# A change to a kernel

A Trainium2 kernel in raw Bass. Each change is traced through the code before it is run; then its result is given, and at the end why.

## The inputs

The reference program's inputs, by name, type and shape:

~~~text
x: float32 [12500, 256]
src: int32 [212500]
dst: int32 [212500]
edge_weight: float32 [212500]
L0_ffn_gamma: float32 [256]
L0_ffn_beta: float32 [256]
L0_ffn_Wr: float32 [256, 8]
L0_ffn_br: float32 [8]
L0_ffn_W1: float32 [8, 256, 512]
L0_ffn_b1: float32 [8, 512]
L0_ffn_W2: float32 [8, 512, 256]
L0_ffn_b2: float32 [8, 256]
~~~

## The kernel

This version passes the check below. Parts that the changes do not touch are left out, as marked.

~~~python
import numpy as np
import concourse.bass as bass
from concourse import mybir
from contextlib import ExitStack
F32 = mybir.dt.float32
F32R = mybir.dt.float32r
BF16 = mybir.dt.bfloat16
I32 = mybir.dt.int32
U32 = mybir.dt.uint32
ALU = mybir.AluOpType
ACT = mybir.ActivationFunctionType
AX = mybir.AxisListType
P = 128
N, D = 12500, 256
NEDGE = 212500
E, H = 8, 512
EPS = 1e-5
KD, KH = D // P, H // P
EROWS, ECOLS = 125, NEDGE // 125
EBLK = -(-ECOLS // P)
# ... lines 21 to 23 left out
ROW0 = 9
PICK = 8
ROUNDS = -(-EBLK * EROWS // PICK)
G = 7
TILES = -(-N // P)
GROUPS = TILES // G
PARTS = ((0, 4), (4, G))
PAIRS = [(s, min(s + 2, G)) for s in range(0, G, 2)]
NP = len(PAIRS)
LAST = N - (TILES - 1) * P
PAIR = 2 * P
NPAIR = (2 * N - E) // PAIR + E
CAP = (TILES + 2) * P
SPARE = 2
TABLE = NPAIR + 7
SLOTS = E * CAP + SPARE * P
META = 4
ROW = D + META
OUT_ROWS = N + PAIR
PIECES = E * KD
EARLY = 8
W2B = 2
BESIDE = GROUPS - 2
LATE = [(2, n) for n in range(BESIDE, PIECES)] + [(1, n) for n in range(EARLY, PIECES)]
LB = 5
ZB = 2
MB = 4
YB = 4
UN = 4
RZ = 3
TAIL = UN + NPAIR % UN
def wait_from(engine, sem, value):
    if not isinstance(value, int) or value > 0:
# ... lines 57 to 67 stand in the diff
PLACE_STEPS = 10
def experts(nc, engine, tile_expert, i):
    _, numbers = nc.values_load_multi_w_load_instructions(
        tile_expert[0:1, bass.ds(UN * i, 8)], engines=(engine.engine,), min_val=0, max_val=E - 1,
        skip_runtime_bounds_check_because="the table is cut off at the last expert")
    return numbers
class Steps:
    def __init__(self, engine, sem, start):
        self.engine, self.sem, self.start, self.n = engine, sem, start, 0
    def did(self, ins):
        ins.then_inc(self.sem, 1)
        self.n += 1
    def wait(self, apart=None):
        self.engine.wait_ge(self.sem, self.start + self.n)
        if apart is not None:
            self.engine.sem_inc(apart, 1)
    def then(self, ins):
        self.did(ins)
        self.wait()
def build(nc, x, src, dst, edge_weight, gamma, beta, Wr, br, W1, b1, W2, b2, out):
    ctx = ExitStack()
    with ctx:
        def sb(name, shape, dt):
            return ctx.enter_context(nc.sbuf_tensor(name, shape, dt))
        def sem(name):
            return ctx.enter_context(nc.semaphore(name))
        slots = nc.dram_tensor("slots", [SLOTS, ROW], F32, kind="Internal").ap()
# ... lines 95 to 100 left out
        onesb = sb("onesb", [P, P], BF16)
        before = sb("before", [P, P], BF16)
        iota_d = sb("iota_d", [P, D], F32)
# ... lines 104 to 135 left out
        n_max = sb("n_max", [1, 1], I32)
        bn6 = sb("bn6", [P, 2, G, 6], F32)
        mv = sb("mv", [P, 2, G, 2], F32)
        var_u = sb("var_u", [P, 2, G], F32)
# ... lines 140 to 163 stand in the diff
        tiles_f = sb("tiles_f", [P, E], F32)
        ends = sb("ends", [P, E], F32)
        jump = sb("jump", [P, E], F32)
# ... lines 167 to 174 stand in the diff
        wadd = sb("wadd", [P, 2], F32)
        b1T = sb("b1T", [P, E * KH], F32)
# ... lines 177 to 203 stand in the diff
        key_raw = raw[0]
# ... lines 205 to 217 stand in the diff
        zin = [sb(f"zin{i}", [P, 2, ROW], F32) for i in range(ZB)]
        xh = [sb(f"xh{i}", [P, KD * PAIR], F32R) for i in range(2)]
        xl = [sb(f"xl{i}", [P, KD * PAIR], F32R) for i in range(2)]
# ... lines 221 to 228 stand in the diff
        dve_passed = sem("dve_passed")
        pool_passed = sem("pool_passed")
        raw_in = [sem(f"raw_in{h}") for h in range(2)]
        small_in = sem("small_in")
# ... lines 233 to 253 left out
        stage2_in = [sem(f"stage2_in{i}") for i in range(W2B)]
        w2_high = sem("w2_high")
        w2_low = sem("w2_low")
        late_in = [sem(f"late_in{i}") for i in range(LB)]
        late_high = sem("late_high")
        late_low = sem("late_low")
        late_read = sem("late_read")
# ... lines 261 to 266 left out
        x_in = [[sem(f"x_in{i}_{h}") for h in range(2)] for i in range(2)]
        x1_out = [sem(f"x1_out{h}") for h in range(2)]
# ... lines 269 to 283 left out
        gap_ready = sem("gap_ready")
        egap_ready = sem("egap_ready")
        chosen_ready = sem("chosen_ready")
# ... lines 287 to 297 stand in the diff
        xh_ready = sem("xh_ready")
        xl_ready = sem("xl_ready")
        meta_step = sem("meta_step")
        yid_ready = sem("yid_ready")
        meta_ready = sem("meta_ready")
# ... lines 303 to 310 left out
        y_ready = sem("y_ready")
        y_out = [[sem(f"y_out{i}_{n}") for n in range(2)] for i in range(YB)]
        x_tiled = x[0:(TILES - 1) * P, :].rearrange("(n p) d -> p n d", p=P)
        out_tiled = out[0:(TILES - 1) * P, :].rearrange("(n p) d -> p n d", p=P)
        def load_edges(engine, a, i):
            rows = a.rearrange("(p c) -> p c", p=EROWS)
            for h, (left, right) in enumerate(EHALF):
                for lo, hi in EPARTS:
                    engine.dma_start(raw[i].bitcast(a.dtype)[lo:hi, left:right], rows[lo:hi, left:right]).then_inc(raw_in[h], 16)
        block = ctx.enter_context(nc.Block())
        @block.sync
        def _(sp):
# ... lines 323 to 328 left out
            def load_x(g, b, h, full=True):
                lo, hi = PARTS[h]
                if full or h == 0:
                    sp.dma_start(xg[b][:, lo:hi, :], x_tiled[:, bass.ds(g * G + lo, hi - lo), :]).then_inc(x_in[b][h], 16)
                else:
                    sp.dma_start(xg[b][:, lo:hi - 1, :], x_tiled[:, g * G + lo:g * G + hi - 1, :]).then_inc(x_in[b][h], 16)
# ... lines 335 to 353 left out
            def load_late(m):
                b, (w, n) = m % LB, LATE[m]
                if m < W2B:
                    sp.wait_ge(w2_low, BESIDE - W2B + m + 1)
                elif m < LB:
                    sp.wait_ge(xT_mm, NP * GROUPS)
                else:
                    sp.wait_ge(late_low, m - LB + 1)
                    if LATE[m - LB][0] == 1:
                        sp.wait_ge(late_read, m - LB - (PIECES - BESIDE) + 1)
                if w == 2:
                    sp.dma_start(late[b].rearrange("p (k d) -> p k d", k=2), piece2(n)).then_inc(late_in[b], 16)
                else:
                    sp.dma_start(late[b], piece1(n)).then_inc(late_in[b], 16)
# ... lines 368 to 371 left out
            sp.wait_ge(block_turned, EBLK)
# ... lines 373 to 383 left out
            turn_over(GROUPS - 3, 1, full=False)
            load_w2(GROUPS - 4)
            turn_over(GROUPS - 2, 0, load=False)
            load_w2(GROUPS - 3)
            for m in range(LB):
                load_late(m)
            lo, hi = PARTS[1]
            sp.wait_ge(g_added, NP * GROUPS)
            sp.dma_start(out_tiled[:, (GROUPS - 1) * G:(GROUPS - 1) * G + lo, :], x1g[:, 0:lo, :]).then_inc(x1_out[0], 16)
            sp.dma_start(out_tiled[:, (GROUPS - 1) * G + lo:TILES - 1, :], x1g[:, lo:G - 1, :]).then_inc(x1_out[1], 16)
# ... lines 394 to 404 stand in the diff
                for h in range(2):
# ... lines 406 to 444 stand in the diff
            pool.wait_ge(s_const, 3)
            pool.affine_select(out=ident[:, :], in_=ident[:, :], compare_op=ALU.not_equal, fill=1.0,
                               base=0, pattern=[[-1, P]], channel_multiplier=1)
            pool.affine_select(out=before[:, :], in_=before[:, :], compare_op=ALU.is_gt, fill=0.0,
                               base=0, pattern=[[1, P]], channel_multiplier=-1)
            pool.memset(ones[:, :], 1.0)
            pool.iota(first_no[:, :], pattern=[[0, 1]], base=1 - ROW0 * ECOLS, channel_multiplier=1, allow_small_or_imprecise_dtypes=True)
# ... lines 452 to 461 left out
            pool.iota(tok[:, :], pattern=[[P, G]], base=0, channel_multiplier=1, allow_small_or_imprecise_dtypes=True).then_inc(s_const, 1)
            def low1(n):
                e, k = n // KD, n % KD
                wait_apart(pool, w1_high, n + 1, pool_passed)
                pool.tensor_tensor(w1l[:, e, k, :], stage[n], w1h[:, e, k, :].bitcast(F32), ALU.subtract).then_inc(w1_low, 1)
            def fetch(r):
                wait_apart(pool, wanted_ready, r + 1, pool_passed)
                for j in range(PICK):
                    pool.indirect_dma_start(pw[:, j:j + 1], None, edge_weight.rearrange("(n a) -> n a", a=1),
                                            bass.IndirectOffsetOnAxis(ap=wanted[:, j:j + 1], axis=0)).then_inc(weights_in, 16)
            fetch(0)
            pool.wait_ge(n_max_ready, 1)
            most = pool.value_load(n_max[0:1, 0:1], min_val=0, max_val=ECT)
            with pool.If(most > PICK):
                with pool.Fori(1, ROUNDS) as r:
# ... lines 477 to 482 stand in the diff
                wait_apart(pool, routed, g + 1, pool_passed)
                for s in range(G):
# ... lines 485 to 493 stand in the diff
                for c in range(YB):
                    if c != u and (c < u or not isinstance(i, int) or i > 0):
                        for n in range(2):
                            wait_apart(pool, y_out[c][n], 16 * (i if c < u else i - 1) + apart, pool_passed)
                wait_apart(pool, yid_ready, j + 1, pool_passed)
                for n in range(2):
                    wait_apart(pool, y_ready, 2 * j + n + 1, pool_passed)
                    pool.indirect_dma_start(out[:, :], bass.IndirectOffsetOnAxis(ap=yid[u % MB][:, n:n + 1], axis=0),
                                            ysb[u % YB][:, n, :], None, compute_op=ALU.add).then_inc(y_out[u % YB][n], 16)
            for h in range(2):
                pool.wait_ge(x1_out[h], 16 * (GROUPS + h))
            pool.wait_ge(filled, 16 * (E + 2))
# ... lines 506 to 509 left out
            with pool.Fori(2, NPAIR // UN) as i:
                for u in range(UN):
                    scatter_add(i, u)
            for u in range(NPAIR % UN):
                scatter_add(NPAIR // UN, u)
# ... lines 515 to 520 stand in the diff
                return bank[b][:, 0:n]
            pe.wait_ge(s_const, 4)
            for i in range(EBLK):
                if i % 7 == 0:
                    pe.wait_ge(keys_ready, i // 7 + 1)
                m = P if i < EBLK - 1 else ELAST
                nc.tensor.transpose(bank[i // 4][0:m, (i % 4) * P:(i % 4) * P + EROWS],
                                    key_raw[:, i * P:i * P + m], ident[0:EROWS, 0:EROWS]).then_inc(block_turned, 1)
            pe.wait_ge(block_out, 4)
            pe.wait_ge(wrg_ready, 1)
            for k in range(KD):
                last = nc.tensor.matmul(bank[6][:, 0:E], betb[:, k, :], wr[:, k, :], start=(k == 0), stop=(k == KD - 1))
            last.then_inc(lbias_mm, 1)
            def bias_columns(out_, w_, n):
                e, k = n // KD, n % KD
                for hb in range(KH):
                    at = E * KH * k + KH * e + hb
                    last = nc.tensor.matmul(out_[:, at:at + 1], w_[:, hb * P:(hb + 1) * P], bet[:, k:k + 1], start=True, stop=True)
                return last
            def bias(lo, hi):
                for n in range(lo, hi):
                    pe.wait_ge(stage_in[n], 16)
                    bias_columns(bank[7][:, 64:], stage[n], n).then_inc(w1_read, 1)
            def late_bias(lo, hi):
                for m in range(lo, hi):
                    if LATE[m][0] == 1:
                        pe.wait_ge(late_in[m % LB], 16 * (m // LB) + 16)
                        bias_columns(bank[6][:, 64:], late[m % LB], LATE[m][1]).then_inc(late_read, 1)
            bias(0, BIAS_FIRST)
            def pick_rows(r):
# ... lines 551 to 553 left out
                for q in range(2):
                    last = nc.tensor.matmul(bank[q], ones[:, :], diag_key[:, 4 * q:4 * q + 4, :].rearrange("p j n -> p (j n)"), start=True, stop=True)
                last.then_inc(rows_ready, 1)
            def product(turn_no, column):
                for j in range(PICK):
                    pe.wait_ge(hot_ready, PICK * turn_no + j + 1)
                    for m in range(KD):
                        last = nc.tensor.matmul(bank[4 + m][:, column:column + D], hot_s[j % 2][:, m * P:(m + 1) * P], hot_d[j % 2],
# ... lines 562 to 577 left out
            def turn(pair, source, target):
                for a, s in enumerate(range(*pair)):
                    for k in range(KD):
                        last = nc.tensor.transpose(target[:, a * D + k * P:a * D + (k + 1) * P], source[:, s, k * P:(k + 1) * P], ident[:, :])
                return last
            def turn_x(g, q):
# ... lines 584 to 586 left out
                turn(PAIRS[q], xn, bank[q % 2]).then_inc(xT_mm, 1)
            def edge_product(g, q):
                pe.wait_ge(xT_ready, NP * g + q + 1)
                wait_from(pe, g_added, used(g, q))
                for a in range(PAIRS[q][1] - PAIRS[q][0]):
                    for k in range(KD):
                        last = nc.tensor.matmul(bank[2 + q % 2][:, a * D:(a + 1) * D], xT[q % 2][:, a * D + k * P:a * D + (k + 1) * P], table[:, k, :],
                                                start=(k == 0), stop=(k == KD - 1))
                last.then_inc(g_ready, 1)
            def turn_z(g, q, b):
                pe.wait_ge(z_ready, G * g + PAIRS[q][1])
                turn(PAIRS[q], zg[b], bank[4 + q % 2]).then_inc(zT_mm, 1)
            def logits(g, q):
                pe.wait_ge(zT_ready, NP * g + q + 1)
                for a, s in enumerate(range(*PAIRS[q])):
                    for k in range(KD):
                        last = nc.tensor.matmul(bank[6][:, s * E:(s + 1) * E], zT[q % 2][:, a * D + k * P:a * D + (k + 1) * P], wrg[:, k, :],
                                                start=(k == 0), stop=(k == KD - 1))
                last.then_inc(logits_ready, 1)
# ... lines 606 to 611 left out
            def group(g, b, x_side=True, z_side=True, older=True):
# ... lines 613 to 616 left out
                    turn_x(g, 2)
                    turn_x(g, 3)
                if older:
                    ranks(g - 2)
# ... lines 621 to 634 stand in the diff
            group(0, 0, z_side=False, older=False)
            group(1, 1, older=False)
            for g in range(2, GROUPS):
                group(g, g % 2)
            group(GROUPS, 0, x_side=False)
# ... lines 640 to 646 stand in the diff
            pe.wait_ge(w2_low, BESIDE)
            pe.wait_ge(late_low, len(LATE))
            def turn_pair(i, u):
                j, b = UN * i + u, u % 2
                pe.wait_ge(z_in[u % ZB], 16 * (UN // ZB) * i + 16 * (u // ZB) + 16)
                wait_from(pe, xl_ready, j - 1)
                for k in range(KD):
                    for n in range(2):
                        last = nc.tensor.transpose(bank[b][:, k * PAIR + n * P:k * PAIR + (n + 1) * P], zin[u % ZB][:, n, k * P:(k + 1) * P], ident[:, :])
                last.then_inc(zx_mm, 1)
            def up(i, u):
# ... lines 658 to 660 left out
                for q in range(2):
                    wait_from(pe, h_ready, 2 * (j - 2) + q + 1 if isinstance(i, int) else 2 * j + q - 3)
                    for m in range(2):
                        hb = 2 * q + m
                        for k in range(KD):
                            for w, xs in ((0, xh), (1, xh), (0, xl)):
                                last = nc.tensor.matmul(bank[2 + 2 * b + q][:, m * PAIR:(m + 1) * PAIR], w1s[b][:, w, k, hb * P:(hb + 1) * P],
                                                        xs[b][:, k * PAIR:(k + 1) * PAIR], start=(k == 0 and w == 0 and xs is xh),
                                                        stop=(k == KD - 1 and xs is xl))
                    last.then_inc(h_mm, 1)
# ... lines 671 to 709 left out
        def _(dve):
# ... lines 711 to 725 left out
            for k in range(KD):
                v.tensor_scalar(wrg[:, k, :], wr[:, k, :], gam[:, k:k + 1], None, ALU.mult)
                last = v.tensor_scalar(betb[:, k, :], ones[:, :], bet[:, k:k + 1], None, ALU.mult)
# ... lines 729 to 795 left out
            def pick_round(r, start, spare=None, second=None):
                first = spare is not None
# ... lines 798 to 885 left out
            def route(g, b, full=True):
                t = Steps(dve, route_step, ROUTE_STEPS * g)
                dve.wait_ge(logits_ready, NP * g + NP)
                t.did(v.tensor_tensor(lg[:, :, :], bank[6][:, 0:G * E].rearrange("p (s e) -> p s e", s=G), over_tiles(lbias[:, :]), ALU.add))
                yield
                for k, l in ((0, lg), (1, lg2)):
                    t.wait()
                    t.did(v.tensor_reduce(best[:, k, :], l[:, :, :], AX.X, ALU.max))
                    yield
                    t.wait()
                    t.did(v.tensor_tensor(tmp8[:, :, :], l[:, :, :], over_experts(best[:, k, :]), ALU.is_equal))
                    yield
                    t.wait()
                    t.did(v.tensor_tensor(tmp8[:, :, :], tmp8[:, :, :], over_tiles(first_e[:, :]), ALU.mult))
                    yield
                    t.wait()
                    t.did(v.tensor_reduce(which[:, k, :], tmp8[:, :, :], AX.X, ALU.max))
                    yield
                    t.wait()
                    t.did(v.tensor_tensor(oh[:, k, :, :], over_tiles(first_e[:, :]), over_experts(which[:, k, :]), ALU.is_equal))
                    yield
                    if k == 0:
                        t.wait()
                        t.did(v.scalar_tensor_tensor(out=lg2[:, :, :], in0=oh[:, 0, :, :], scalar=-3.0e38, in1=lg[:, :, :], op0=ALU.mult, op1=ALU.add))
                        yield
                v.tensor_tensor(gap[:, :], best[:, 1, :], best[:, 0, :], ALU.subtract).then_inc(gap_ready, 1)
                t.wait()
                by_tile = chosen[:, :, 1:G + 1].rearrange("p e s -> p s e")
                t.did(v.tensor_tensor(by_tile, oh[:, 0, :, :], oh[:, 1, :, :], ALU.add))
                if not full:
                    t.did(v.tensor_scalar(rowok[:, :], rowok[:, :], float(LAST), None, ALU.is_lt))
                    t.wait()
                    t.did(v.tensor_scalar(chosen[:, :, G], chosen[:, :, G], rowok[:, :], None, ALU.mult))
                yield
                t.wait(apart=dve_passed)
                v.tensor_tensor_scan(out=earlier[:, :, :].rearrange("p e s -> p (e s)"), data0=running[:, :, :].rearrange("p e s -> p (e s)"),
                                     data1=chosen[:, :, :].rearrange("p e s -> p (e s)"), initial=0.0, op0=ALU.mult, op1=ALU.add).then_inc(chosen_ready, 1)
                yield
                t.did(v.tensor_copy(zg[b][:, :, D], tok[:, :]))
                t.did(v.tensor_scalar(zg[b][:, :, D + 1], which[:, 0, :], -1.0, float(E), ALU.mult, ALU.add))
                t.wait()
                t.did(v.tensor_scalar(tok[:, :], tok[:, :], float(G * P), None, ALU.add))
                assert t.n == ROUTE_STEPS or not full, t.n
                yield
            def place(g, b):
                t = Steps(dve, place_step, PLACE_STEPS * g)
                dve.wait_ge(rank_ready, g + 1)
                t.did(v.tensor_tensor(rank[:, :, :], bank[7][:, 0:G * E].rearrange("p (e s) -> p s e", e=E), over_tiles(base_e[:, :]), ALU.add))
                t.did(v.tensor_copy(chosen[:, :, 0], earlier[:, :, G]))
                dve.wait_ge(egap_ready, g + 1)
                t.did(v.tensor_scalar(esum[:, :], egap[:, :], 1.0, None, ALU.add))
                yield
                t.wait()
                t.did(v.reciprocal(wtop[:, :], esum[:, :]))
                t.did(v.tensor_tensor(tmp8b[:, :, :], oh[:, 0, :, :], rank[:, :, :], ALU.mult))
                yield
                t.wait()
                t.did(v.tensor_copy(zg[b][:, :, D + 2], wtop[:, :]))
                t.did(v.tensor_tensor(wsec[:, :], egap[:, :], wtop[:, :], ALU.mult))
                with nc.allow_low_precision(reason="summed in float32, whole numbers below 2^24"):
                    t.did(v.tensor_reduce(pos[b][:, 0, :], tmp8b[:, :, :], AX.X, ALU.add))
                yield
                t.wait()
                t.did(v.tensor_tensor(zg[b][:, :, D + 3], wsec[:, :], wtop[:, :], ALU.subtract))
                t.did(v.tensor_tensor(tmp8b[:, :, :], oh[:, 1, :, :], rank[:, :, :], ALU.mult))
                yield
                t.wait()
                with nc.allow_low_precision(reason="summed in float32, whole numbers below 2^24"):
                    v.tensor_reduce(pos[b][:, 1, :], tmp8b[:, :, :], AX.X, ALU.add).then_inc(routed, 1)
                assert t.n == PLACE_STEPS, t.n
            def low_late(m):
                (w, n), a = LATE[m], late[m % LB]
                e, k = n // KD, n % KD
                dve.wait_ge(late_high, m + 1)
                if w == 2:
                    v.tensor_tensor(w2l[:, e, 2 * k:2 * k + 2, :], a.rearrange("p (k d) -> p k d", k=2),
                                    w2h[:, e, 2 * k:2 * k + 2, :].bitcast(F32), ALU.subtract).then_inc(late_low, 1)
                else:
                    v.scalar_tensor_tensor(out=w1l[:, e, k, :], in0=a, scalar=gam[:, k:k + 1], in1=w1h[:, e, k, :].bitcast(F32),
                                           op0=ALU.mult, op1=ALU.subtract).then_inc(late_low, 1)
# ... lines 966 to 973 stand in the diff
                    for _ in range(4):
                        fill(scales)
                for _ in places:
                    fill(scales)
                def add(q):
                    lo, hi = PAIRS[q]
                    if not first:
                        for h, part in enumerate(PARTS):
                            if lo == part[0]:
                                dve.wait_ge(x1_out[h], 16 * g)
                        dve.wait_ge(z_ready, G * (g - 1) + hi)
                    dve.wait_ge(g_ready, NP * g + q + 1)
                    v.tensor_tensor(x1g[:, lo:hi, :], bank[2 + q % 2][:, 0:(hi - lo) * D].rearrange("p (s d) -> p s d", d=D),
                                    xg[b][:, lo:hi, :], ALU.add).then_inc(g_added, 1)
# ... lines 988 to 1001 left out
                t.wait(apart=dve_passed)
# ... lines 1003 to 1006 left out
                t.wait()
# ... lines 1008 to 1013 left out
                t.wait()
# ... lines 1015 to 1017 left out
                for _ in router:
# ... lines 1019 to 1022 left out
                if g == GROUPS - 1:
                    low2(g - 2)
            group(0, 0, first=True)
            group(1, 1)
            for g in range(2, GROUPS - 2):
# ... lines 1028 to 1040 stand in the diff
            t.then(v.tensor_copy(cnt[:, :], bank[6][:, 0:E]))
            t.did(v.tensor_tensor(tail_i[:, :], cnt[0:1, :], base_e[0:1, :], ALU.add))
            t.then(v.tensor_scalar(cnt_i[:, :], cnt[:, :], float(PAIR - 1), None, ALU.add))
            t.then(v.tensor_scalar(tiles_i[:, :], cnt_i[:, :], 8, None, ALU.arith_shift_right))
            t.then(v.tensor_copy(tiles_f[:, :], tiles_i[:, :]))
            t.did(v.tensor_tensor_scan(out=ends[:, :], data0=ones[:, 0:E], data1=tiles_f[:, :], initial=0.0, op0=ALU.mult, op1=ALU.add))
            t.did(v.tensor_scalar(jump[:, :], tiles_f[:, :], float(-PAIR), float(CAP), ALU.mult, ALU.add))
            t.then(v.tensor_scalar(tile_row[:, :], iota_d[:, 0:TABLE], float(PAIR), None, ALU.mult))
            for e in range(E):
                t.did(v.scalar_tensor_tensor(out=tile_e[:, :], in0=iota_d[:, 0:TABLE], scalar=ends[:, e:e + 1], in1=tile_e[:, :], op0=ALU.is_ge, op1=ALU.add))
                t.then(v.tensor_scalar(tmp_t[:, :], iota_d[:, 0:TABLE], ends[:, e:e + 1], jump[:, e:e + 1], ALU.is_ge, ALU.mult))
                t.then(v.tensor_tensor(tile_row[:, :], tile_row[:, :], tmp_t[:, :], ALU.add))
            v.tensor_scalar(tile_i[:, 0, :], tile_e[0:1, :], float(E - 1), None, ALU.min)
            v.tensor_scalar(tile_i[:, 1, :], tile_row[0:1, :], float(E * CAP), None, ALU.min).then_inc(tables_ready, 1)
            t = Steps(dve, turn_step, 0)
# ... lines 1056 to 1061 stand in the diff
                dve.wait_ge(z_in[b], 16 * (UN // ZB) * i + 16 * (u // ZB) + 16)
                wait_from(dve, y_ready, 2 * (j - MB + 1))
                wait_from(dve, meta_ready, j)
                v.scalar_tensor_tensor(out=wadd[:, :], in0=z[:, :, D + 1], scalar=tile_e[:, bass.ds(j, 1)], in1=z[:, :, D + 3],
                                       op0=ALU.not_equal, op1=ALU.mult).then_inc(meta_step, 1)
                v.tensor_copy(yrow[r][:, :], z[:, :, D]).then_inc(meta_step, 1)
                dve.wait_ge(meta_step, 2 * j + 2)
                v.tensor_tensor(ywt[r][:, :], wadd[:, :], z[:, :, D + 2], ALU.add).then_inc(meta_ready, 1)
            def y_rows(i, u):
                j, r = UN * i + u, u % MB
                for n in range(2):
                    wait_from(dve, y_out[u % MB][n], 16 * (i + u // UN))
                v.tensor_copy(yid[r][:, :], yrow[r][:, :]).then_inc(yid_ready, 1)
            def x_low(i, u):
                b = u % 2
                dve.wait_ge(xh_ready, UN * i + u + 1)
                v.tensor_tensor(xl[b][:, :], bank[b], xh[b][:, :].bitcast(F32), ALU.subtract).then_inc(xl_ready, 1)
            def w_stage(i, u, e):
                j, b = UN * i + u, u % 2
                wait_from(dve, h_mm, 2 * (j - 1))
                v.tensor_copy(w1s[b][:, :, :, :].rearrange("p w k h -> p (w k h)"), w1[:, bass.ds(e, 1), :, :, :].rearrange("p a w k h -> p (a w k h)")).then_inc(w_staged, 1)
            def h_low(i, u, q):
                j, b = UN * i + u, u % 2
                half = slice(q * 2 * PAIR, (q + 1) * 2 * PAIR)
                dve.wait_ge(hh_ready, 2 * j + q + 1)
# ... lines 1087 to 1095 stand in the diff
                    v.tensor_tensor(y, y, bank[6 + n][:, D:2 * D], ALU.add).then_inc(y_added, 1)
            def pair_step(i, u, es, left=UN):
                if left > 2:
                    x_low(i, u + 2)
# ... lines 1100 to 1108 left out
            for m in range(LB, len(LATE)):
# ... lines 1110 to 1113 left out
            half = EARLY // KD * KH
            for lo, hi, a in ((0, half, bank[7]), (half, E * KH, bank[6])):
                t.then(v.tensor_tensor(b1raw[:, lo:hi], a[:, 64 + lo:64 + hi], b1raw[:, lo:hi], ALU.add))
                last = v.tensor_tensor(b1T[:, lo:hi], a[:, 64 + E * KH + lo:64 + E * KH + hi], b1raw[:, lo:hi], ALU.add)
# ... lines 1118 to 1123 stand in the diff
            x_low(0, 0)
            x_low(0, 1)
            meta(0, 0)
            meta(0, 1)
# ... lines 1128 to 1132 left out
            with dve.Fori(1, NPAIR // UN - 1) as i:
# ... lines 1134 to 1140 left out
        def _(act):
# ... lines 1142 to 1144 left out
            act.wait_ge(s_const, 4)
# ... lines 1146 to 1148 left out
            for q in range(4):
                hi = min(4 * q + 4, EBLK)
                act.wait_ge(block_turned, hi)
                full = hi - 4 * q - (1 if q == 3 else 0)
# ... lines 1153 to 1186 left out
            def z_norm(g, s, b):
                nc.scalar.activation(zg[b][:, s, 0:D], x1g[:, s, :], ACT.Identity, scale=rs[:, 0, s:s + 1],
                                     bias=shift[:, 0, s:s + 1]).then_inc(z_ready, 1)
            def width(q):
                return (PAIRS[q][1] - PAIRS[q][0]) * D
            def x_copy(g, q):
                act.wait_ge(xT_mm, NP * g + q + 1)
                wait_from(act, g_ready, used(g, q))
                copy(xT[q % 2][:, 0:width(q)], bank[q % 2][:, 0:width(q)]).then_inc(xT_ready, 1)
            def z_copy(g, q):
                act.wait_ge(zT_mm, NP * g + q + 1)
                wait_from(act, logits_ready, used(g, q))
                copy(zT[q % 2][:, 0:width(q)], bank[4 + q % 2][:, 0:width(q)]).then_inc(zT_ready, 1)
# ... lines 1200 to 1202 left out
            def group(g, b, x_side=True, z_side=True, older=True):
# ... lines 1204 to 1214 left out
                    x_norm(g, 5, b)
                    x_norm(g, 6, b)
                    x_copy(g, 2)
                if older:
# ... lines 1219 to 1235 stand in the diff
            for s in range(G):
                x_norm(0, s, 0)
            for n in range(BIAS_FIRST, EARLY):
                high1(n)
# ... lines 1240 to 1244 left out
            for g in range(2, GROUPS):
# ... lines 1246 to 1254 left out
            def x_high(i, u):
                j, b = UN * i + u, u % 2
                act.wait_ge(zx_mm, j + 1)
                wait_from(act, h_mm, 2 * (j - 1))
                copy(xh[b][:, :], bank[b]).then_inc(xh_ready, 1)
            def gelu(i, u, q, e):
# ... lines 1261 to 1263 left out
                for m in range(2):
                    hb = 2 * q + m
                    ins = nc.scalar.activation(hact[q][:, m * PAIR:(m + 1) * PAIR], bank[2 + 2 * b + q][:, m * PAIR:(m + 1) * PAIR], ACT.Gelu,
                                               bias=b1T[:, bass.ds(KH * e + hb, 1)])
                ins.then_inc(h_ready, 1)
            def h_high(i, u, q):
                j, b = UN * i + u, u % 2
                half = slice(q * 2 * PAIR, (q + 1) * 2 * PAIR)
                act.wait_ge(h_ready, 2 * j + q + 1)
                wait_from(act, y_mm, 2 * (j - 1))
                copy(hh[b][:, half], hact[q][:, :]).then_inc(hh_ready, 1)
            def y_scale(i, u):
                j, b = UN * i + u, u % 2
# ... lines 1277 to 1284 stand in the diff
                    h_high(i, u, q)
            def pair_step(i, u, es, left=UN):
                if left > 2:
                    x_high(i, u + 2)
                if not (isinstance(i, int) and i == 0 and u == 0):
                    y_scale(i, u - 1)
# ... lines 1291 to 1296 stand in the diff
            x_high(0, 1)
            hidden(0, 0, es[0])
            for u in range(UN):
                pair_step(0, u, es)
            with act.Fori(1, NPAIR // UN - 1) as i:
# ... lines 1302 to 1304 left out
            es = experts(nc, act, tile_i[:, 0, :], NPAIR // UN - 1)
# ... lines 1306 to 1310 left out
def kernel(**inputs):
# ... lines 1312 to 1315 left out
    for name in _INS:
        a = np.ascontiguousarray(inputs[name])
        arrays[f"in_{name}_dram"] = a
        args.append(nc.dram_tensor(f"in_{name}_dram", a.shape, mybir.dt.from_np(a.dtype), kind="ExternalInput").ap())
    args.append(nc.dram_tensor("out_0_dram", (OUT_ROWS, D), F32, kind="ExternalOutput").ap())
# ... lines 1321 to 1323 left out
~~~

## The check

Each version is built for the chip and then run in the instruction-level simulator with its race detector on. The run must end, and the outputs must be finite and agree with the reference within bounds. A version can fail by a data race, a semaphore race, a deadlock, NaN or inf, wrong values, a read of memory that it has not written, or a refusal by the build. The simulator fills memory that was never written with NaN and refuses most reads of bytes that still belong to an earlier tile.

## Change 1, to the kernel above

~~~diff
--- before.py
+++ after.py
@@ -57,11 +57,14 @@
         engine.wait_ge(sem, value)
 def used(g, q):
     return NP * g + max(q - 1, 0)
+def ring(g):
+    return g % RZ if g < GROUPS - 1 else RZ
 def wait_apart(engine, sem, value, apart):
     engine.wait_ge(sem, value)
     engine.sem_inc(apart, 1)
 BIAS_FIRST = 3
 PER_ROUND = 28
+LAST_SENDS = 16 * 2 * G
 X_STEPS = 26
 STATS_STEPS = 26
 ROUTE_STEPS = 16
@@ -140,24 +143,18 @@
         rs_a = sb("rs_a", [P, 2, G], F32)
         rs = sb("rs", [P, 2, G], F32)
         shift = sb("shift", [P, 2, G], F32)
-        lg = sb("lg", [P, G, E], F32)
-        lg2 = sb("lg2", [P, G, E], F32)
-        tmp8 = sb("tmp8", [P, G, E], F32)
-        tmp8b = sb("tmp8b", [P, G, E], F32)
-        oh = sb("oh", [P, 2, G, E], F32)
         best = sb("best", [P, 2, G], F32)
         which = sb("which", [P, 2, G], F32)
         chosen = sb("chosen", [P, E, G + 1], BF16)
         earlier = sb("earlier", [P, E, G + 1], BF16)
         running = sb("running", [P, E, G + 1], BF16)
         rowok = sb("rowok", [P, 1], F32)
-        rank = sb("rank", [P, G, E], F32)
         gap = sb("gap", [P, G], F32)
         egap = sb("egap", [P, G], F32)
         esum = sb("esum", [P, G], F32)
         wtop = sb("wtop", [P, G], F32)
         wsec = sb("wsec", [P, G], F32)
-        pos = [sb(f"pos{i}", [P, 2, G], U32) for i in range(RZ)]
+        pos = [sb(f"pos{i}", [P, 2, G], U32) for i in range(RZ + 1)]
         cnt = sb("cnt", [P, E], F32)
         cnt_i = sb("cnt_i", [P, E], I32)
         tiles_i = sb("tiles_i", [P, E], I32)
@@ -167,8 +164,8 @@
         tile_e = sb("tile_e", [P, TABLE], F32)
         tile_i = sb("tile_i", [1, 2, TABLE], I32)
         turn_i = sb("turn_i", [1, TABLE], I32)
+        need_i = sb("need_i", [1, TABLE], I32)
         tail_i = sb("tail_i", [1, E], I32)
-        filler = sb("filler", [P, 2, ROW], F32)
         ywt = [sb(f"ywt{i}", [P, 2], F32) for i in range(MB)]
         yrow = [sb(f"yrow{i}", [P, 2], F32) for i in range(MB)]
         yid = [sb(f"yid{i}", [P, 2], U32) for i in range(MB)]
@@ -177,27 +174,34 @@
         def front(name, shape, dt):
             return front_ctx.enter_context(nc.sbuf_tensor(name, shape, dt))
         front_ctx = ExitStack()
+        XG = G * D
+        ECT = EBLK * EROWS
+        stage2_all = front("stage2_all", [P, W2B * H], F32)
+        arena_s = front("arena_s", [P, 2 * ECT], F32)
+        hots = front("hots", [P, 4 * D], F32)
+        lg = front("lg", [P, G, E], F32)
+        lg2 = front("lg2", [P, G, E], F32)
+        tmp8 = front("tmp8", [P, G, E], F32)
+        tmp8b = front("tmp8b", [P, G, E], F32)
+        rank = front("rank", [P, G, E], F32)
+        oh = front("oh", [P, 2, G, E], F32)
+        stage_more = front("stage_more", [P, H], F32)
+        arena_z = front("arena_z", [P, RZ * G * ROW], F32)
+        arena_x = front("arena_x", [P, 3 * XG], F32)
         table = front("table", [P, KD, D], F32)
-        stage2_all = front("stage2_all", [P, W2B * H], F32)
-        XG = G * D
-        arena_x = front("arena_x", [P, 3 * XG], F32)
-        arena_z = front("arena_z", [P, RZ * G * ROW], F32)
-        stage_more = front("stage_more", [P, H], F32)
-        hots = front("hots", [P, 4 * D], F32)
-        xg = [arena_x[:, b * XG:(b + 1) * XG].rearrange("p (s d) -> p s d", s=G) for b in range(2)]
-        xn = arena_x[:, 2 * XG:3 * XG].rearrange("p (s d) -> p s d", s=G)
+        xg = [arena_x[:, (2 - b) * XG:(3 - b) * XG].rearrange("p (s d) -> p s d", s=G) for b in range(2)]
+        xn = arena_x[:, 0:XG].rearrange("p (s d) -> p s d", s=G)
         stage2 = [stage2_all[:, i * H:(i + 1) * H] for i in range(W2B)]
         stage = [arena_z[:, G * ROW + i * H:G * ROW + (i + 1) * H] for i in range(EARLY - 1)] + [stage2[0]]
-        late = stage2 + [arena_x[:, 2 * XG + i * H:2 * XG + (i + 1) * H] for i in range(LB - W2B)]
+        late = stage2 + [arena_x[:, i * H:(i + 1) * H] for i in range(LB - W2B)]
         betb = arena_z[:, 2 * H:2 * H + KD * P].rearrange("p (k m) -> p k m", k=KD)
         table_id = stage_more.rearrange("p (k d) -> p k d", k=KD)
+        filler = hots[:, 0:2 * ROW].rearrange("p (n d) -> p n d", n=2)
         hot_s = [hots[:, i * D:(i + 1) * D] for i in range(2)]
         hot_d = [hots[:, (2 + i) * D:(3 + i) * D] for i in range(2)]
-        ECT = EBLK * EROWS
         place_raw = arena_z[0:EROWS, 0:ECOLS].bitcast(I32)
         diag_key = arena_z[:, 0:PICK * P].rearrange("p (j n) -> p j n", j=PICK)
         zg = [arena_z[:, b * G * ROW:(b + 1) * G * ROW].rearrange("p (s d) -> p s d", s=G) for b in range(RZ)]
-        arena_s = front("arena_s", [P, 2 * ECT], F32)
         score = arena_s[:, 0:ECT]
         junk = arena_s[:, ECT:2 * ECT]
         raw = [arena_x[0:EROWS, 0:ECOLS], arena_x[0:EROWS, ECOLS:2 * ECOLS]]
@@ -205,13 +209,17 @@
         diag_no = junk[:, 0:PICK * P].rearrange("p (j n) -> p j n", j=PICK)
         later = [junk[:, 0:PICK * P], arena_z[:, 0:PICK * P]]
         newer = junk[:, PICK * P:PICK * P + KD * D].bitcast(I32).rearrange("p (k d) -> p k d", k=KD)
-        counted = arena_x[:, 2 * XG:2 * XG + ECT]
+        counted = arena_x[:, 0:ECT]
         xT = [arena_s[:, 2 * i * D:2 * (i + 1) * D] for i in range(2)]
         zT = [arena_s[:, 4 * D:6 * D], stage_more[:, :]]
         x1g = arena_s[:, 6 * D:6 * D + XG].rearrange("p (s d) -> p s d", s=G)
         tile_row = arena_s[:, 0:TABLE]
         tmp_t = arena_s[:, TABLE:2 * TABLE]
         since = arena_s[0:1, 2 * TABLE:3 * TABLE]
+        need = arena_s[0:1, 3 * TABLE:4 * TABLE]
+        full_i = arena_s[0:1, 4 * TABLE:4 * TABLE + E].bitcast(I32)
+        full_f = arena_s[0:1, 4 * TABLE + E:4 * TABLE + 2 * E]
+        stop = arena_s[0:1, 4 * TABLE + 2 * E:4 * TABLE + 3 * E]
         front_ctx.close()
         w1s = [sb(f"w1s{i}", [P, 2, KD, H], F32R) for i in range(2)]
         b2all = sb("b2all", [P, E, D], F32)
@@ -221,8 +229,9 @@
         hact = [sb(f"hact{i}", [P, 2 * PAIR], F32) for i in range(2)]
         hh = [sb(f"hh{i}", [P, KH * PAIR], F32R) for i in range(2)]
         hl = [sb(f"hl{i}", [P, KH * PAIR], F32R) for i in range(2)]
-        ysum = [sb(f"ysum{i}", [P, 2 * D], F32) for i in range(2)]
         ysb = [sb(f"ysb{i}", [P, 2, D], F32) for i in range(YB)]
+        zlast = sb("zlast", [P, G * ROW], F32)
+        zg.append(zlast.rearrange("p (s d) -> p s d", s=G))
         psum = ctx.enter_context(nc.psum_tensor("psum", [P, 8, 512], F32))
         bank = [psum[:, i, :] for i in range(8)]
         s_const = sem("s_const")
@@ -287,11 +296,15 @@
         rank_ready = sem("rank_ready")
         routed = sem("routed")
         sent = [sem(f"sent{i}") for i in range(RZ)]
+        sent_last = sem("sent_last")
         count_mm = sem("count_mm")
         count_step = sem("count_step")
         tables_ready = sem("tables_ready")
         turn_step = sem("turn_step")
         turns_ready = sem("turns_ready")
+        need_step = sem("need_step")
+        needs_ready = sem("needs_ready")
+        filler_ready = sem("filler_ready")
         filled = sem("filled")
         z_in = [sem(f"z_in{i}") for i in range(ZB)]
         zx_mm = sem("zx_mm")
@@ -394,11 +407,11 @@
             sp.dma_start(out[(TILES - 1) * P:N, :], x1g[0:LAST, G - 1, :]).then_inc(x1_out[1], 16)
             for m in range(LB, len(LATE)):
                 load_late(m)
-            sp.wait_ge(s_const, 4)
+            sp.wait_ge(filler_ready, 2)
             sp.dma_start(out[N:OUT_ROWS, :].rearrange("(n p) d -> p n d", p=P), filler[:, :, 0:D]).then_inc(filled, 16)
             sp.dma_start(slots[E * CAP:SLOTS, :].rearrange("(n p) d -> p n d", p=P), filler[:, :, :]).then_inc(filled, 16)
             sp.wait_ge(tables_ready, 1)
-            for e in range(E):
+            for e in range(E // 2):
                 r = sp.value_load(tail_i[0:1, e:e + 1], min_val=0, max_val=E * CAP)
                 sp.dma_start(slots[bass.ds(r, PAIR), :].rearrange("(n p) d -> p n d", p=P), filler[:, :, :]).then_inc(filled, 16)
             for b in range(2):
@@ -406,39 +419,37 @@
                     sp.wait_ge(x_in[b][h], 16 * GROUPS // 2 + 16 * (b + h == 2))
             sp.wait_ge(filled, 16 * (E + 2))
             for b in range(RZ):
-                sp.wait_ge(sent[b], 16 * 2 * G * len(range(b, GROUPS, RZ)))
+                sp.wait_ge(sent[b], 16 * 2 * G * len(range(b, GROUPS - 1, RZ)))
             sp.wait_ge(late_low, len(LATE))
             sp.wait_ge(late_read, PIECES - EARLY)
             def pair_row(i, u):
                 return sp.value_load(tile_i[0:1, 1, bass.ds(UN * i + u, 1)], min_val=0, max_val=SLOTS - PAIR)
-            def load_z(r, u):
+            def load_z(i, u):
+                r = pair_row(i, u)
+                if not (isinstance(i, int) and i == 0 and u < ZB):
+                    sp.wait_ge(zx_mm, UN * i + u - ZB + 1)
+                    sp.wait_ge(meta_ready, UN * i + u - ZB + 1)
+                sp.wait_ge(sent_last, sp.value_load(need_i[0:1, bass.ds(UN * i + u, 1)], min_val=16, max_val=LAST_SENDS))
                 sp.dma_start(zin[u % ZB][:, :, :], slots[bass.ds(r, PAIR), :].rearrange("(p n) d -> p n d", n=2)).then_inc(z_in[u % ZB], 16)
             for h in range(2):
                 sp.wait_ge(x1_out[h], 16 * (GROUPS + h))
+            sp.wait_ge(needs_ready, 1)
             for u in range(ZB):
-                load_z(pair_row(0, u), u)
+                load_z(0, u)
             sp.dma_start(b2all[:, :, :], b2.rearrange("(a e) d -> a e d", a=1).to_broadcast([P, E, D])).then_inc(b2_in, 16)
-            def next_z(i, u):
-                r = pair_row(i, u)
-                sp.wait_ge(zx_mm, UN * i + u - ZB + 1)
-                sp.wait_ge(meta_ready, UN * i + u - ZB + 1)
-                load_z(r, u)
             for u in range(ZB, UN):
-                next_z(0, u)
+                load_z(0, u)
             with sp.Fori(1, NPAIR // UN) as i:
                 for u in range(UN):
-                    next_z(i, u)
+                    load_z(i, u)
             for u in range(NPAIR % UN):
-                next_z(NPAIR // UN, u)
+                load_z(NPAIR // UN, u)
         @block.gpsimd
         def _(pool):
             for i in range(EBLK):
                 lo, hi = i * P, min((i + 1) * P, ECOLS)
-                pool.iota(place_raw[:, lo:hi], pattern=[[0, hi - lo]], base=(ROW0 << 20) + (i << 16), channel_multiplier=1 << 20)
-            pool.memset(filler[:, :, 0:D], 0.0)
-            pool.memset(filler[:, :, D + 1:ROW], 0.0).then_inc(s_const, 1)
-            for n in range(2):
-                pool.iota(filler[:, n, D:D + 1], pattern=[[0, 1]], base=N + n * P, channel_multiplier=1, allow_small_or_imprecise_dtypes=True)
+                last = pool.iota(place_raw[:, lo:hi], pattern=[[0, hi - lo]], base=(ROW0 << 20) + (i << 16), channel_multiplier=1 << 20)
+            last.then_inc(s_const, 1)
             pool.memset(ident[:, :], 0.0).then_inc(s_const, 1)
             pool.memset(onesb[:, :], 1.0)
             pool.memset(before[:, :], 1.0).then_inc(s_const, 1)
@@ -477,6 +488,10 @@
                     with pool.If(most > PICK * r):
                         fetch(r)
             pool.wait_ge(table_ready, 1)
+            pool.memset(filler[:, :, 0:D], 0.0)
+            pool.memset(filler[:, :, D + 1:ROW], 0.0)
+            for n in range(2):
+                pool.iota(filler[:, n, D:D + 1], pattern=[[0, 1]], base=N + n * P, channel_multiplier=1, allow_small_or_imprecise_dtypes=True).then_inc(filler_ready, 1)
             for n in range(EARLY):
                 low1(n)
             def send(g, b, full=True):
@@ -485,9 +500,9 @@
                     n = P if full or s < G - 1 else LAST
                     for k in range(2):
                         pool.indirect_dma_start(slots[:, :], bass.IndirectOffsetOnAxis(ap=pos[b][0:n, k, s:s + 1], axis=0),
-                                                zg[b][0:n, s, :], None).then_inc(sent[b], 16)
+                                                zg[b][0:n, s, :], None).then_inc(sent[b] if b < RZ else sent_last, 16)
             for g in range(GROUPS):
-                send(g, g % RZ, full=(g < GROUPS - 1))
+                send(g, ring(g), full=(g < GROUPS - 1))
             def scatter_add(i, u):
                 j = UN * i + u
                 apart = 16 if isinstance(i, int) and i < 2 else pool.value_load(turn_i[0:1, bass.ds(j, 1)], min_val=0, max_val=16)
@@ -515,6 +530,7 @@
             for c in range(YB):
                 for n in range(2):
                     pool.wait_ge(y_out[c][n], 16 * ((NPAIR - c + YB - 1) // YB))
+            pool.wait_ge(sent_last, LAST_SENDS)
         @block.tensor
         def _(pe):
             def wide(b, n):
@@ -621,14 +637,14 @@
                 if x_side:
                     edge_product(g, 1)
                 if z_side:
-                    turn_z(g - 1, 0, (g - 1) % RZ)
-                    turn_z(g - 1, 1, (g - 1) % RZ)
+                    turn_z(g - 1, 0, ring(g - 1))
+                    turn_z(g - 1, 1, ring(g - 1))
                     logits(g - 1, 0)
                 for q in range(2, NP):
                     if x_side:
                         edge_product(g, q)
                     if z_side:
-                        turn_z(g - 1, q, (g - 1) % RZ)
+                        turn_z(g - 1, q, ring(g - 1))
                         logits(g - 1, q - 1)
                 if z_side:
                     logits(g - 1, NP - 1)
@@ -640,7 +656,8 @@
             ranks(GROUPS - 1)
             late_bias(0, 2 * LB - 1)
             pe.wait_ge(routed, GROUPS)
-            nc.tensor.matmul(bank[6][:, 0:E], onesb[:, :], earlier[:, :, G], start=True, stop=True).then_inc(count_mm, 1)
+            nc.tensor.matmul(bank[6][:, 0:E], onesb[:, :], earlier[:, :, G], start=True, stop=True)
+            nc.tensor.matmul(bank[6][:, E:2 * E], onesb[:, :], earlier[:, :, 0], start=True, stop=True).then_inc(count_mm, 1)
             pe.wait_ge(tables_ready, 1)
             late_bias(2 * LB - 1, len(LATE))
             pe.wait_ge(w1_low, EARLY)
@@ -966,8 +983,8 @@
             def group(g, b, first=False, last=False, loads=1):
                 t = Steps(dve, stats_step, STATS_STEPS * g)
                 scales = iter(()) if last else second_scales if first else x_scales(g + 1, 1 - b, loads)
-                router = iter(()) if first else route(g - 1, (g - 1) % RZ)
-                places = iter(()) if g < 2 else place(g - 2, (g - 2) % RZ)
+                router = iter(()) if first else route(g - 1, ring(g - 1))
+                places = iter(()) if g < 2 else place(g - 2, ring(g - 2))
                 def fill(steps):
                     next(steps, None)
                 if not first:
@@ -1028,13 +1045,13 @@
                 group(g, g % 2)
             group(GROUPS - 2, 0, loads=2)
             group(GROUPS - 1, 1, last=True)
-            for _ in place(GROUPS - 2, (GROUPS - 2) % RZ):
+            for _ in place(GROUPS - 2, ring(GROUPS - 2)):
                 pass
             for m in range(LB):
                 low_late(m)
-            for _ in route(GROUPS - 1, (GROUPS - 1) % RZ, full=False):
+            for _ in route(GROUPS - 1, ring(GROUPS - 1), full=False):
                 pass
-            for _ in place(GROUPS - 1, (GROUPS - 1) % RZ):
+            for _ in place(GROUPS - 1, ring(GROUPS - 1)):
                 pass
             t = Steps(dve, count_step, 0)
             dve.wait_ge(count_mm, 1)
@@ -1056,6 +1073,17 @@
             t.then(v.scalar_tensor_tensor(out=since[:, :], in0=tile_e[0:1, :], scalar=float(-CAP), in1=tile_row[0:1, :], op0=ALU.mult, op1=ALU.add))
             t.then(v.scalar_tensor_tensor(out=since[:, :], in0=tile_e[0:1, :], scalar=float(E), in1=since[:, :], op0=ALU.is_lt, op1=ALU.mult))
             v.tensor_scalar(turn_i[:, :], since[:, :], float((YB - 1) * PAIR), 16.0, ALU.is_lt, ALU.mult).then_inc(turns_ready, 1)
+            t = Steps(dve, need_step, 0)
+            t.did(v.tensor_copy(full_i[:, :], bank[6][0:1, E:2 * E]))
+            t.did(v.tensor_tensor(stop[:, :], ends[0:1, :], tiles_f[0:1, :], ALU.subtract))
+            t.did(v.tensor_scalar(need[:, :], tile_e[0:1, :], -1.0, None, ALU.mult))
+            t.wait()
+            t.then(v.tensor_scalar(full_i[:, :], full_i[:, :], 8, None, ALU.arith_shift_right))
+            t.then(v.tensor_copy(full_f[:, :], full_i[:, :]))
+            t.then(v.tensor_tensor(stop[:, :], stop[:, :], full_f[:, :], ALU.add))
+            for e in range(E):
+                t.then(v.scalar_tensor_tensor(out=need[:, :], in0=iota_d[0:1, 0:TABLE], scalar=stop[:, e:e + 1], in1=need[:, :], op0=ALU.is_ge, op1=ALU.add))
+            v.tensor_scalar(need_i[:, :], need[:, :], float(LAST_SENDS - 16), 16.0, ALU.mult, ALU.add).then_inc(needs_ready, 1)
             def meta(i, u):
                 j, b, r = UN * i + u, u % ZB, u % MB
                 z = zin[b]
@@ -1087,9 +1115,8 @@
                 v.tensor_tensor(hl[b][:, half], hact[q][:, :], hh[b][:, half].bitcast(F32), ALU.subtract).then_inc(hl_ready, 1)
             def y_bias(i, u, e):
                 j, b = UN * i + u, u % 2
-                wait_from(dve, y_ready, 2 * (j - 1))
                 for n in range(2):
-                    y = ysum[b][:, n * D:(n + 1) * D]
+                    y = ysb[u % YB][:, n, :]
                     dve.wait_ge(y_mm, 2 * j + n + 1)
                     v.tensor_tensor(y, bank[6 + n][:, 0:D], b2all[:, bass.ds(e, 1), :].rearrange("p a d -> p (a d)"), ALU.add).then_inc(y_first, 1)
                     dve.wait_ge(y_first, 2 * j + n + 1)
@@ -1118,6 +1145,8 @@
             last.then_inc(bias_ready, 1)
             dve.wait_ge(late_low, len(LATE))
             dve.wait_ge(tables_ready, 1)
+            for h in range(2):
+                dve.wait_ge(x1_out[h], 16 * (GROUPS + h))
             es = experts(nc, dve, tile_i[:, 0, :], 0)
             w_stage(0, 0, es[0])
             w_stage(0, 1, es[1])
@@ -1219,17 +1248,18 @@
                     exp_gap(g - 2)
                 if z_side:
                     act.wait_ge(z_scale_ready, g)
-                    wait_from(act, sent[(g - 1) % RZ], 16 * 2 * G * ((g - 1) // RZ))
+                    if g < GROUPS:
+                        wait_from(act, sent[ring(g - 1)], 16 * 2 * G * ((g - 1) // RZ))
                     for s in range(4):
-                        z_norm(g - 1, s, (g - 1) % RZ)
+                        z_norm(g - 1, s, ring(g - 1))
                     z_copy(g - 1, 0)
                 if x_side:
                     x_copy(g, 3)
                 if z_side:
-                    z_norm(g - 1, 4, (g - 1) % RZ)
-                    z_norm(g - 1, 5, (g - 1) % RZ)
+                    z_norm(g - 1, 4, ring(g - 1))
+                    z_norm(g - 1, 5, ring(g - 1))
                     z_copy(g - 1, 1)
-                    z_norm(g - 1, 6, (g - 1) % RZ)
+                    z_norm(g - 1, 6, ring(g - 1))
                     z_copy(g - 1, 2)
                     z_copy(g - 1, 3)
             act.wait_ge(x_scale_ready, 1)
@@ -1277,8 +1307,7 @@
                 act.wait_ge(meta_ready, j + 1)
                 for n in range(2):
                     act.wait_ge(y_added, 2 * j + n + 1)
-                    wait_from(act, y_out[u % YB][n], 16 * (i + u // UN))
-                    nc.scalar.activation(ysb[u % YB][:, n, :], ysum[b][:, n * D:(n + 1) * D], ACT.Copy, scale=ywt[u % MB][:, n:n + 1]).then_inc(y_ready, 1)
+                    nc.scalar.activation(ysb[u % YB][:, n, :], ysb[u % YB][:, n, :], ACT.Copy, scale=ywt[u % MB][:, n:n + 1]).then_inc(y_ready, 1)
             def hidden(i, u, e):
                 for q in range(2):
                     gelu(i, u, q, e)
@@ -1291,6 +1320,10 @@
                 if left > 1:
                     hidden(i, u + 1, es[u + 1])
             act.wait_ge(tables_ready, 1)
+            act.wait_ge(filler_ready, 2)
+            for e in range(E // 2, E):
+                r = act.value_load(tail_i[0:1, e:e + 1], min_val=0, max_val=E * CAP)
+                act.dma_start(slots[bass.ds(r, PAIR), :].rearrange("(n p) d -> p n d", p=P), filler[:, :, :]).then_inc(filled, 16)
             act.wait_ge(bias_ready, 1)
             es = experts(nc, act, tile_i[:, 0, :], 0)
             x_high(0, 0)
~~~

### Trace

1. Hunks in order.
- Constants: `ring(g)` gives g % 3 for g < 13 and 3 for g = 13; `LAST_SENDS` = 16·2·7 = 224.
- lg, lg2, tmp8, tmp8b, oh and rank move to the front region; `pos` gets a fourth entry.
- `need_i` is added; `filler` becomes a view of `hots`.
- Front order is now stage2_all, arena_s, hots, the routing buffers, stage_more, arena_z, arena_x, table; xg, xn, late and counted are remapped. need, full_i, full_f and stop are new arena_s views.
- `ysum` goes; `zlast` is added as zg[3].
- Semaphores sent_last, need_step, needs_ready and filler_ready are added.
- SP: filler waits on filler_ready, issues four tail fills instead of eight, waits for 13 groups of sends, and load_z waits on sent_last by a register value.
- Pool: the filler is built after table_ready; group 13 sends on sent_last; a final wait is added.
- PE: a second count matmul goes into bank 6 columns 8:16.
- DVE: a need chain follows the turn chain; y_bias writes ysb; x1_out is waited before staging.
- ACT: sent waits skip group 13, y_scale works in place, ACT issues four tail fills.

2. Geometry. TILES = 98, GROUPS = 14, ECOLS = 1700, EBLK = 14, ECT = 1750, XG = 1792, ROW = 260, NPAIR = 105, TABLE = 112. Front byte offsets without padding:
- stage2_all 0–4096, arena_s 4096–18096, hots 18096–22192.
- routing buffers 22192–23760, stage_more to 25808, arena_z to 47648, arena_x to 69152, table to 71200.

Back offsets:
- w1s 0–16384, b2all to 24576, zin to 28736, xh and xl to 36928.
- hact to 41024, hh to 49216, hl to 57408, ysb to 65600, zlast 65600–72880.

The region grows little, and ysum's 4096 bytes are freed.

3. Does zlast overwrite live front data? It covers the top of xg[0] (61984–69152) and all of table. Group 13 has b = 1, so it uses xg[1] at 54816–61984. Table's last readers are edge_product(13, q), which increment g_ready. DVE's add(q) waits `g_ready, NP * g + q + 1`, and ACT writes zlast only after `act.wait_ge(z_scale_ready, g)` with g = 14. The increment of z_scale_ready is in omitted lines, but it scales the sum that add(q) makes. No fault shows here.

4. Does w1s or b2all overwrite live front data? x1g is at 10240–17408, inside w1s[1] and b2all. DVE gains `dve.wait_ge(x1_out[h], 16 * (GROUPS + h))` before w_stage(0, 0), and SP has the same waits before load_z and b2all. The filler is at 18096–20176, inside b2all; SP waits `filled, 16 * (E + 2)` = 160, fed by 2 + 4 DMAs from SP and 4 from ACT. That total is complete, so both overlaps are closed. The need views at 4096 + 1344 bytes upward lie in w1s[0]; DVE reads and later overwrites them, with low_late instructions and the late_low wait between.

5. Who writes filler before its DMA? Pool, after table_ready, with two increments of filler_ready; SP and ACT wait for 2. The memsets carry no increment, but the Trainium skill says each Pool core runs its own partitions in sequence, and filler memset and iota use the same partitions. The older s_const count keeps four increments, since the place_raw iota takes over the first. hot_s and hot_d are old by table_ready; the lines that increment it are left out.

6. ysb in place. y_bias(j) now overwrites ysb[u % 4] while the scatter of pair j − 4 may read it. y_rows waits `y_out[u % MB][n], 16 * (i + u // UN)`, which is 16·i for u below 4, hence every earlier use of the slot. Whether y_rows precedes y_bias on DVE depends on omitted pair_step lines. ACT follows y_added, and the scatter follows y_ready, so that part is ordered.

7. Values of need. stop_e = (ends − tiles) + floor(before/256); need = Σ(iota ≥ stop) − Σ(iota ≥ ends). It is 1 for tiles of an expert that the last group can touch, else 0. need_i is 224 or 16. `earlier[:, :, 0]` is the scan's first column per expert, the running count before group 13, so the second matmul gives the right number. A matmul's `start=True` clears bits only, so columns 0:8 keep their data.

8. Is the read of bank 6 ordered against PE? PE runs:
`nc.tensor.matmul(bank[6][:, E:2 * E], ...).then_inc(count_mm, 1)`, then `pe.wait_ge(tables_ready, 1)`, then `late_bias(2 * LB - 1, len(LATE))`.
late_bias writes `bank[6][:, 64:]`. Before the change DVE's only count read, `t.then(v.tensor_copy(cnt[:, :], bank[6][:, 0:E]))`, finished ahead of the tables_ready increment. The new read is `t.did(v.tensor_copy(full_i[:, :], bank[6][0:1, E:2 * E]))`. It stands after both tables_ready and turns_ready are raised.

9. Could late_bias be held back by something else? BESIDE = 12, PIECES = 16, so LATE has 4 entries of kind 2 and 8 of kind 1, 12 in all, and late_bias covers m = 9, 10, 11, all kind 1.
For m = 9 PE waits `late_in[4] >= 32`. SP's load_late(9) waits late_low ≥ 5 and late_read ≥ 1. low_late(0) to low_late(4) run on DVE before route(13), giving late_low = 5; late_bias(0, 9) reads m = 4 first, giving late_read = 1. So m = 9 may already have landed when tables_ready rises.
m = 10 needs late_low ≥ 6, from the DVE loop over `range(LB, len(LATE))`, which stands after the need chain; that one is ordered. Only m = 9 is free: four matmuls into bank 6 columns 64 upward, partitions 0–127, against DVE's read of partition 0 of bank 6.

10. Do disjoint columns save it? The Trainium skill's PSUM page says that a TensorE write and a VectorE read of one bank and quadrant collide whatever the columns, with wrong data read. Partition 0 is in quadrant 0, which the bias columns write. No PE wait names needs_ready or need_step, and DVE waits for nothing from late_bias m = 9 before its copy. The pair is unordered in both directions. On a given schedule the bias may be finished before the copy, yet nothing enforces that.

11. Remaining places. `sp.wait_ge(sent_last, ...)` with 16 is met while fourteen sends share one semaphore. The DMA page warns that the partial count can be filled by any of them. Where need is 0 no data depends on that 16, yet the wait is one that different increments can meet. It comes after needs_ready, later than step 8. Ungated load_z reads rows below those group 13 writes for that expert, or, past the last expert, the spare filler rows, so the DRAM rows differ. The end wait `pool.wait_ge(sent_last, LAST_SENDS)` is complete: 14 sends × 16 = 224.

12. Weighing. The layout, filler and zlast moves are closed by printed waits, except where lines are omitted. The bank 6 read moved past the semaphore that guarded that bank, and the m = 9 bias writes have no other order against it. The partial sent_last wait ranks second and is met later. The forecast is a race reported on PSUM bank 6 between PE's late bias and DVE's full_i copy.

Verdict before the run: it fails with a data race (chance of passing: 14 in 100).

### Result

The version failed with a data race.

~~~text
PsumBankConflict: PSUM bank conflict (core 0): DVE READ(psum) and the earlier PE WRITE(psum) both use PSUM bank 6, partitions 0-31, and nothing orders them: the earlier instruction is PE instruction #907 and engine DVE is only synchronized with PE instructions through #903.
Prior Instruction I-3133 :  PE Matmult out=[dt.float32@psum_set+3195:[[4096, 128], [1, 1]]] in=[dt.float32@bet_set+1:[[2, 128], [1, 1]], dt.float32@arena_x_set+1408:[[5376, 128], [1, 128]]] start_tensor_calc=True stop_tensor_calc=True tile_size=(128, 128) tile_position=(0, 0)  update:S[late_read]++1
Current Instruction I-6905 : DVE TensorCopy out=[dt.int32@arena_s_set+448:[[3500, 1], [1, 8]]] in=[dt.float32@psum_set+3080:[[4096, 1], [1, 8]]]  update:S[need_step]++1
~~~

## Trying a fix

Steps 8 to 10 found it. The DVE TensorCopy at psum_set+3080, bank 6 column 8, is the full_i read; the PE Matmult at +3195, column 123, updates late_read. DVE is synchronized only through PE #903, not #907. Reading before tables_ready closes it. Step 11's partial sent_last wait is mended too.

~~~diff
--- before.py
+++ after.py
@@ -502,4 +502,6 @@
                         pool.indirect_dma_start(slots[:, :], bass.IndirectOffsetOnAxis(ap=pos[b][0:n, k, s:s + 1], axis=0),
                                                 zg[b][0:n, s, :], None).then_inc(sent[b] if b < RZ else sent_last, 16)
+                        if b == RZ and s == 0 and k == 0:
+                            wait_apart(pool, sent_last, 16, pool_passed)
             for g in range(GROUPS):
                 send(g, ring(g), full=(g < GROUPS - 1))
@@ -1056,4 +1058,5 @@
             t = Steps(dve, count_step, 0)
             dve.wait_ge(count_mm, 1)
+            t.did(v.tensor_copy(full_i[:, :], bank[6][0:1, E:2 * E]))
             t.then(v.tensor_copy(cnt[:, :], bank[6][:, 0:E]))
             t.did(v.tensor_tensor(tail_i[:, :], cnt[0:1, :], base_e[0:1, :], ALU.add))
@@ -1075,5 +1078,4 @@
             v.tensor_scalar(turn_i[:, :], since[:, :], float((YB - 1) * PAIR), 16.0, ALU.is_lt, ALU.mult).then_inc(turns_ready, 1)
             t = Steps(dve, need_step, 0)
-            t.did(v.tensor_copy(full_i[:, :], bank[6][0:1, E:2 * E]))
             t.did(v.tensor_tensor(stop[:, :], ends[0:1, :], tiles_f[0:1, :], ALU.subtract))
             t.did(v.tensor_scalar(need[:, :], tile_e[0:1, :], -1.0, None, ALU.mult))
~~~

Both bank 6 reads now finish before tables_ready, on which PE waits before late_bias m = 9. full_i sits at arena_s 448 to 455, clear of tile_row, tmp_t and since. Pool waits for the first last-group send, so the other thirteen increments follow the 16 that SP may count; the total stays 224. Remaining risk: the left-out pair_step order around ysb, and the overlap of last-group sends with early loads. Neither looks likely to fail. Chance of passing: 77 in 100.

The patched version passed the check.

The pass confirms that the order before `tables_ready` is enough for bank 6, and the patch cures that fault; it was not run on a chip. The need table keeps its purpose. The `sent_last` hunk was not run alone, so no run shows that it was needed. It gives up an overlap: the other thirteen last-group sends are issued only after the first has landed.

## Why change 1 failed

The rule comes from the message and from the PSUM page of the Trainium skill: one bank and quadrant, even at disjoint columns. Before the change the only count read, `cnt`, ended before `tables_ready`, which PE awaits, and that protected it.

A chip would be harmed whenever the accesses overlap: the skill page gives `PSUM_COLLISION` and wrong read data.

The trace in hindsight. The forecast was right. Steps 8 to 10 decided it and hold.

Steps 3, 5 and 6 rested partly on left-out lines: the z_scale_ready and table_ready increments, and the order of y_rows and y_bias. The patched version passed with those lines unchanged, but the pass does not show the lines themselves.

Step 11's second doubt, the wait for 16 among fourteen sends, was not run to a verdict, since the bank 6 fault came first and the patched version orders the sends. An increment that a wait did not count is safe when it is ordered after the wait or after the increments counted. Pool's wait after the first send gives the other thirteen that order. Where need is 0 no data depends on the 16, and elsewhere the wait is for the full 224.

To carry over. When a new PSUM read is added on VectorE, check that a semaphore orders it against every TensorE write to the same bank and quadrant, whatever columns each touches. A read placed after the increment that releases TensorE is not covered by that increment; it can move ahead of it or be ordered by another wait.
